# A change to a kernel

A Trainium2 kernel in raw Bass. Each change is traced through the code before it is run; then its result is given, and at the end why.

## The inputs

From the reference program:

~~~python
kernel_name = 'mk_gnn_resnorm_d1_gnn_r8_f1b6d4'
~~~

The reference program's inputs, by name, type and shape:

~~~text
x: float32 [6250, 128]
src: int32 [200000]
dst: int32 [200000]
L0_gnn_Wq: float32 [2, 128, 128]
L0_gnn_bq: float32 [2, 128]
L0_gnn_Wk: float32 [2, 128, 128]
L0_gnn_bk: float32 [2, 128]
L0_gnn_Wv: float32 [2, 128, 128]
L0_gnn_bv: float32 [2, 128]
L0_gnn_Wo: float32 [2, 128, 128]
L0_gnn_bo: float32 [2, 128]
L0_gnn_Wpos: float32 [2, 128, 128]
L0_gnn_bpos: float32 [2, 128]
L0_gnn_Wdeg: float32 [2, 1, 128]
L0_gnn_bdeg: float32 [2, 128]
L0_gnn_ln1_g: float32 [2, 128]
L0_gnn_ln1_b: float32 [2, 128]
L0_gnn_ln2_g: float32 [2, 128]
L0_gnn_ln2_b: float32 [2, 128]
L0_gnn_W1: float32 [2, 128, 512]
L0_gnn_b1: float32 [2, 512]
L0_gnn_W2: float32 [2, 512, 128]
L0_gnn_b2: float32 [2, 128]
~~~

## The kernel

This version passes the check below. Parts that the changes do not touch are left out, as marked.

~~~python
from contextlib import ExitStack
import concourse.bass as bass
from concourse import mybir
ALU = mybir.AluOpType
ACT = mybir.ActivationFunctionType
AX_X = mybir.AxisListType.X
F32 = mybir.dt.float32
I32 = mybir.dt.int32
BF16 = mybir.dt.bfloat16
U8 = mybir.dt.uint8
P = 128
N, D, H, L, FF, E = 6250, 128, 8, 2, 512, 200000
HD = D // H
NT = -(-N // P)
NP = NT * P
LAST = N - (NT - 1) * P
T = 8
CH = T * P
# ... lines 19 to 31 stand in the diff
WORK = 5
CPT = -(-P * E // (N * CH))
LAG = 1
# ... lines 35 to 41 stand in the diff
TABLES = "natural_log_exp_and_others"
NODE_SLOT = 2 * CPT - 1
# ... lines 44 to 58 left out
def graph_transformer(nc, x, src, dst, Wq, bq, Wk, bk, Wv, bv, Wo, bo, Wpos, bpos, Wdeg, bdeg,
                      ln1_g, ln1_b, ln2_g, ln2_b, W1, b1, W2, b2, out):
    with ExitStack() as ctx:
        def sb(name, shape, dt=F32):
            return ctx.enter_context(nc.sbuf_tensor(name, shape, dt))
        def semaphore(name):
# ... lines 65 to 79 stand in the diff
        att_clip = sb("att_clip", [P, T, H])
        work = sb("work", [P, WORK, 5 * P + QKV + MW + 32])
        w_qkv = sb("w_qkv", [P, L, QKV])
        b_qkv = sb("b_qkv", [P, L, QKV])
        w_pos = sb("w_pos", [P, L, D])
# ... lines 85 to 89 left out
        cols = sb("cols", [P, L, 8 + FC])
        rows = sb("rows", [1, L, 2, D])
        zero_rows = sb("zero_rows", [QROWS - NP, D])
        ident = sb("ident", [P, P])
        down = sb("down", [P, P])
        up = sb("up", [P, P])
        ones = sb("ones", [P, P])
# ... lines 97 to 102 left out
        any_win = sb("any_win", [P, 2], I32)
        any_base = sb("any_base", [P, 1])
        win_rows = sb("win_rows", [1, NW, 2], I32)
# ... lines 106 to 120 stand in the diff
        msg = [scratch[:, 5 * CH + i * T * MW:5 * CH + (i + 1) * T * MW].rearrange("p (t m) -> p t m", t=T)
               for i in range(2)]
        accf = acc[:].rearrange("p w m -> p (w m)")
        in_acc = NW * MW // QKV
# ... lines 125 to 159 stand in the diff
        x_padded, digits_ready = semaphore("x_padded"), semaphore("digits_ready")
# ... lines 161 to 180 stand in the diff
        kv_out = [semaphore(f"kv_out{i}") for i in range(WORK)]
        q_out = [semaphore(f"q_out{i}") for i in range(WORK)]
        rows_out = [semaphore(f"rows_out{i}") for i in range(WORK)]
        own_step, own_score, own_exp, own_msg = (semaphore(f"own_{n}") for n in ("step", "score", "exp", "msg"))
        node_mm = {name: semaphore(f"node_{name}") for name in BANKED.values()}
        den_step, mean_ready, mean_col, res_added = (semaphore(n) for n in ("den_step", "mean_ready", "mean_col", "res_added"))
        stat_step, stat_ready, norm_step, norm_ready, norm_row = (
            semaphore(n) for n in ("stat_step", "stat_ready", "norm_step", "norm_ready", "norm_row"))
        hidden_ready, gelu_ready, ff_added, acc_cleared = (
            semaphore(n) for n in ("hidden_ready", "gelu_ready", "ff_added", "acc_cleared"))
        next_ready, deg_scaled, pos_ready, qkv_ready, x_added = (
            semaphore(n) for n in ("next_ready", "deg_scaled", "pos_ready", "qkv_ready", "x_added"))
# ... lines 193 to 201 left out
        def ws(j):
            w = work[:, j % WORK, :]
            o = 5 * P + QKV
            return (w[:, 0:P], w[:, P:2 * P], w[:, 2 * P:6 * P], w[:, 5 * P:o], w[:, o:o + MW], w[:, o + MW:o + MW + 32])
        def real(j):
# ... lines 207 to 214 stand in the diff
            def const(to, what):
                e.dma_start(to, what, allow_slow_non_contiguous=True).then_inc(weights_in, 16)
            for l in range(L):
                for i, (W, b) in enumerate(((Wq, bq), (Wk, bk), (Wv, bv))):
# ... lines 219 to 242 left out
        def wait_tables(e, l, of):
            if l == 0:
                for queue in range(2):
                    e.wait_ge(tables_out[2 * of + queue], 16 * len([g for g in groups if g[0] % 2 == queue]))
# ... lines 247 to 257 stand in the diff
                e.wait_ge(spread, n - 1)
            w = e.value_load(window[0:1, c:c + 1], min_val=0, max_val=NW - 1)
            e.dma_start(q_win[:, n % 2, :], q_table[l][bass.ds(w * HALF, P), :]).then_inc(q_in[n % 2], 16)
        def node_sync(e, l, j, k):
# ... lines 262 to 280 left out
            elif k == 24:
                e.wait_ge(qkv_ready, j + 1)
                e.dma_start(kv_table[l + 1][tile, :], qkv[:, D:QKV]).then_inc(kv_out[s], 16)
                e.dma_start(q_table[l + 1][tile, :], qkv[:, 0:D]).then_inc(q_out[s], 16)
        def all_written(e):
            for s in range(WORK):
# ... lines 287 to 314 stand in the diff
        def hist_product(e, s):
            e.wait_ge(hist_hot, 2 * s + 2)
            for k in range(HG):
# ... lines 318 to 320 left out
        def early_tensor(e, i):
            if i < NT:
# ... lines 323 to 379 stand in the diff
            for t in range(T):
                m = e.matmul(edge_sum, hot[n % 2][:, t, :], msg[n % 2][:, t, :], start=t == 0, stop=t == T - 1)
            m.then_inc(edge_summed, 1)
        def node_tensor(e, l, j, k, chunks):
            if k not in BANKED:
                return
            name = BANKED[k]
# ... lines 387 to 394 stand in the diff
                e.wait_ge(own_msg, nth(l, j, ""))
                if chunks:
# ... lines 397 to 430 left out
            elif name == "pos":
# ... lines 432 to 434 left out
                e.matmul(ps[:, 0:P], g[0:NT, 0:D], deg_zT[:], start=False, stop=True).then_inc(done, 1)
            elif name == "qkv":
                e.wait_ge(pos_ready, j + 1)
                e.matmul(ps[:, 0:QKV], row, w_qkv[:, l + 1, :], start=True, stop=True).then_inc(done, 1)
# ... lines 439 to 473 stand in the diff
                        allow_slow_non_contiguous=True).then_inc(bounds_in, 16)
            e.dma_start(last_i[0:1, NC - 1:NC], dst[E - 1:E].rearrange("(a b) -> a b", a=1)).then_inc(bounds_in, 16)
            e.wait_ge(pool_step, 8)
            for l in range(L):
# ... lines 478 to 510 stand in the diff
                      for at, i in ((9, 0), (16, 1)) if k == at]
        row_order = [(l, j, i) for l in range(L) for slot in node_steps(l) for j, k in slot
# ... lines 513 to 532 left out
        def node_scalar(e, l, j, k):
# ... lines 534 to 548 left out
            elif k == 12:
                e.wait_ge(node_mm["hidden_t"], i)
                e.activation(col, ps("hidden_t")[:, 0:P], ACT.Identity, scale=cols[:, l, 4:5],
                             bias=cols[:, l, 5:6]).then_inc(hidden_ready, 1)
            elif k == 14:
                e.wait_ge(node_mm["ff_in"], i)
                for f in range(FC):
                    a = e.activation(g[:, f * P:(f + 1) * P], ps("ff_in")[:, f * P:(f + 1) * P], ACT.Gelu,
                                     bias=cols[:, l, 8 + f:9 + f])
# ... lines 558 to 563 left out
            elif k == 19:
                e.wait_ge(node_mm["next_t"], j + 1)
                e.activation(col, ps("next_t")[:, 0:P], ACT.Identity, scale=cols[:, l + 1, 2:3],
                             bias=cols[:, l + 1, 3:4]).then_inc(next_ready, 1)
            elif k == 20:
                e.wait_ge(node_mm["ff_out"], i)
                e.activation(g[0:NT, 0:D], w_deg[:], ACT.Copy, scale=ident[0:NT, j:j + 1]).then_inc(deg_scaled, 1)
            elif k == 22:
                e.wait_ge(node_mm["pos"], j + 1)
                e.activation(row, ps("pos")[:, 0:P], ACT.Identity, bias=cols[:, l + 1, 6:7]).then_inc(pos_ready, 1)
        def scalar_edges(e):
# ... lines 575 to 588 stand in the diff
            def __init__(self, engine, sem, n=0):
# ... lines 590 to 594 left out
        def rsqrt(e, step, v, y, t):
            step(e.tensor_scalar, t.bitcast(I32), v.bitcast(I32), 1, None, ALU.logical_shift_right)
            step(e.tensor_scalar, y.bitcast(I32), t.bitcast(I32), -1.0, RSQRT_MAGIC, ALU.mult, ALU.add)
            for _ in range(NEWTON):
                step(e.tensor_tensor, t, y, y, ALU.mult)
                step(e.tensor_tensor, t, t, v, ALU.mult)
                step(e.tensor_scalar, t, t, -0.5, 1.5, ALU.mult, ALU.add)
                step(e.tensor_tensor, y, y, t, ALU.mult)
        def hist_step(e, s):
# ... lines 604 to 620 stand in the diff
            step(e.tensor_copy, wide, passes[:])
            step(e.tensor_scalar, passes[:], wide, 1.0, None, ALU.add)
            step(e.tensor_scalar, one_row[:, 1, :], wide, 1.0, None, ALU.add)
# ... lines 624 to 627 left out
            step(e.tensor_scalar, late, iota[0:1, 0:len(turns)], float(P), float(P), ALU.mult, ALU.add)
            step(e.tensor_tensor, late, first_i[:, CPT + LAG:NC:CPT], late, ALU.is_lt)
            step(e.tensor_reduce, one_row[:, 2, 1:2], late, AX_X, ALU.add)
# ... lines 631 to 661 stand in the diff
            step(e.tensor_tensor, w_pos[:], w_pos[:], ident[:].unsqueeze(1).to_broadcast([P, L, P]), ALU.add)
            e.tensor_tensor(cols[:, :, 6:7], cols[:, :, 0:1], cols[:, :, 1:2], ALU.add).then_inc(weights_ready, 1)
            e.tensor_scalar(work[:, 0, 0:P], ones[:], cols[:, 0, 7:8], None, ALU.mult).then_inc(wdeg_ready, 1)
# ... lines 665 to 675 left out
            step(e.tensor_tensor, shift0, mv[:, :, 0], rstd0, ALU.mult)
            e.tensor_scalar(shift0, shift0, -1.0, None, ALU.mult).then_inc(first_stats, 1)
            e.wait_ge(wz_sum, 1)
# ... lines 679 to 713 stand in the diff
            e.wait_ge(deg_ready, 1)
            e.memset(accf, 0.0).then_inc(acc_zero, 1)
        def make_products(e, l, c):
            n = l * NC + c
            e.wait_ge(spread, n + 1)
# ... lines 719 to 721 left out
            e.tensor_tensor(prod.rearrange("p (t d) -> p t d", t=T), q_edge[n % 2].rearrange("p (t d) -> p t d", t=T),
                            kv_ring[:, n % RING_KV, :, 0:D], ALU.mult).then_inc(prod_ready, 1)
        def make_scores(e, l, c):
# ... lines 725 to 731 stand in the diff
            e.wait_ge(score_raw, n + 1)
            e.tensor_tensor(att_ok[:], raw_att, raw_att, ALU.is_equal).then_inc(score_mid, 1)
# ... lines 734 to 752 stand in the diff
            row = acc[:, bass.ds(w, 1), :].rearrange("p a m -> p (a m)")
            e.wait_ge(edge_summed, n + 1)
# ... lines 755 to 764 left out
        def node_vector(e, l, j, k):
# ... lines 766 to 807 left out
            elif k == 17:
                e.wait_ge(norm_ready, norms(l, j, 1))
                to = row if l + 1 < L else col
                e.tensor_scalar(to, x_all[:, j, :], tiny[:, 6:7], tiny[:, 9:10], ALU.subtract, ALU.mult).then_inc(norm_row, 1)
            elif k == 24:
                e.wait_ge(node_mm["qkv"], j + 1)
                e.tensor_tensor(qkv, ps("qkv")[:, 0:QKV], b_qkv[:, l + 1, :], ALU.add).then_inc(qkv_ready, 1)
# ... lines 815 to 828 stand in the diff
                        make_messages(e, l, c)
# ... lines 830 to 833 left out
        def pool_first(e):
# ... lines 835 to 844 left out
            e.iota(win_rows[:, :, 1], pattern=[[1, NW]], base=0, channel_multiplier=0).then_inc(pool_step, 1)
            for j in range(NT):
                row = first_qkv(j, j + 1)[:, 0, :]
                e.wait_ge(early_copy, j + 1)
                e.tensor_tensor(row, row, b_qkv[:, 0, :], ALU.add).then_inc(early_qkv, 1)
# ... lines 850 to 855 stand in the diff
                e.wait_ge(msg_ready, n - RING_KV + 1)
            for t in range(T):
                e.indirect_dma_start(kv_ring[:, n % RING_KV, t, :], None, kv_table[l],
# ... lines 859 to 866 stand in the diff
                    gather(e, l, c)
# ... lines 868 to 875 left out
        def general_loads(e, l):
            n = general_n["sync"]
            window_number = e.alloc_register(f"window_number{l}")
            with e.Fori(0, NC) as c:
# ... lines 880 to 883 left out
                with e.Fori(0, count):
                    e.wait_ge(g_dve, e.snap(n) * DVE_OPS + 1)
                    w = e.snap(window_number, min_val=0, max_val=NW - 1)
                    edges = bass.ds(chunk * CH, CH)
# ... lines 888 to 1041 left out
~~~

## The check

Each version is built for the chip and then run in the instruction-level simulator with its race detector on. The run must end, and the outputs must be finite and agree with the reference within bounds. A version can fail by a data race, a semaphore race, a deadlock, NaN or inf, wrong values, a read of memory that it has not written, or a refusal by the build. The simulator fills memory that was never written with NaN and refuses most reads of bytes that still belong to an earlier tile. The race detector takes semaphore waits and drains, with what follows from them, as order. Queue order serves between TensorE's matmuls and transposes, except in the row-tile case below; on another engine it does not order a compute instruction's write after an earlier compute instruction's read, whatever the distance. It also counts as data races, when nothing orders them, two engines on one PSUM bank and 32-partition quadrant, reads included; two matmuls from different row tiles of one tiling mode into one bank and quadrant; and two Pool instructions in which different Q7 cores both read or both write the same 16 partitions, the cores being counted from each operand's start partition. A wait on an engine's compute instruction covers its earlier compute instructions. Most reads of SBUF or PSUM bytes last written under another tensor's name are refused, padding included.

## Change 1, to the kernel above

~~~diff
--- before.py
+++ after.py
@@ -19,13 +19,17 @@
 NC = -(-E // CH)
 EP = NC * CH
 HALF = P // 2
+SEG = 2 * CH
+NS = EP // SEG
+DIST = 5
 NW = (N - 1) // HALF + 1
 QROWS = (NW - 1) * HALF + P
 MW = D + H
 FC = FF // P
 QKV = 3 * D
 FAR = 1 << 14
-OUTSIDE = 255
+OUTSIDE = 255.0
+ROWS = 3
 LIMIT = 50.0
 EPS = 1e-5
 RING_KV = 4
@@ -35,7 +39,6 @@
 HG = 32
 HSTEPS = NC * T // HG
 HEAD_START = 8
-PLAN_AT = 24
 OUT_TILES = 6
 NEWTON = 3
 RSQRT_MAGIC = float(0x5F3759DF)
@@ -65,15 +68,16 @@
             return ctx.enter_context(nc.semaphore(name))
         kv_table = [nc.dram_tensor(f"kv_table{l}", [NP, 2 * D], F32).ap() for l in range(L)]
         q_table = [nc.dram_tensor(f"q_table{l}", [QROWS, D], F32).ap() for l in range(L)]
-        rel_table = nc.dram_tensor("rel_table", [EP], U8).ap()
+        plan_table = nc.dram_tensor("plan_table", [3, EP], BF16).ap()
         win_table = nc.dram_tensor("win_table", [NW, 2], I32).ap()
         x_all = sb("x_all", [P, NT, D])
         acc = sb("acc", [P, NW, MW])
         kv_ring = sb("kv_ring", [P, RING_KV, T, 2 * D])
         scratch = sb("scratch", [P, 5 * CH + 2 * T * MW])
         src_idx = sb("src_idx", [P, NC * T], I32)
-        rel = sb("rel", [P, NC, T], U8)
-        rel_b = sb("rel_b", [P, 2, CH], U8)
+        plan_mem = sb("plan_mem", [P, ROWS, CH], BF16)
+        plan = plan_mem[0:DIST]
+        place = sb("place", [DIST, P], BF16)
         q_win = sb("q_win", [P, 2, D])
         att = sb("att", [P, 2, T, H])
         att_ok = sb("att_ok", [P, T, H])
@@ -106,15 +110,15 @@
         iota_i = sb("iota_i", [P, P], I32)
         iota = sb("iota", [P, P])
         part = sb("part", [P, 1])
-        neg_part = sb("neg_part", [P, 1])
         small = sb("small", [P, 2])
         window = sb("window", [1, NC], I32)
         deg_z = sb("deg_z", [P, NT])
         deg_zT = sb("deg_zT", [NT, P])
-        by_chunk = sb("by_chunk", [1, 8, NC])
+        by_chunk = sb("by_chunk", [1, 7, NC])
         first_i, last_i, base_i = (by_chunk[:, i, :].bitcast(I32) for i in range(3))
-        base = by_chunk[:, 3, :]
-        one_row = by_chunk[:, 4:8, :]
+        one_row = by_chunk[:, 3:7, :]
+        seg_base = sb("seg_base", [P, 4])
+        place_cols = sb("place_cols", [P, 2 * DIST])
         hot = [scratch[:, i * CH:(i + 1) * CH].rearrange("p (t j) -> p t j", t=T) for i in range(2)]
         hotT = [scratch[:, (2 + i) * CH:(3 + i) * CH] for i in range(2)]
         prod = scratch[:, 4 * CH:5 * CH]
@@ -125,35 +129,46 @@
         def first_qkv(lo, hi):
             mem, first = (accf, 0) if lo < in_acc else (scratch, in_acc)
             return mem[:, (lo - first) * QKV:(hi - first) * QKV].rearrange("p (j n) -> p j n", n=QKV)
+        src_hi = plan_mem[:].rearrange("p r e -> p (r e)")[:, 0:NC * T]
         spare = scratch[:, (NT - in_acc) * QKV:]
         src_lo = spare[:, 0:NC * T // 2].bitcast(BF16)
         stat = spare[:, NC * T // 2:NC * T // 2 + 14 * NT]
         deg_w = stat[:, 0:6 * NT]
-        hist = kv_ring[:].rearrange("p a b c -> p (a b c)").bitcast(BF16)
-        n_lo, n_hi = HALF * HG, NP // HALF * HG
-        hist_lo = [hist[:, i * n_lo:(i + 1) * n_lo].rearrange("p (v g) -> p v g", g=HG) for i in range(2)]
-        hist_hi = [hist[:, 2 * n_lo + i * n_hi:2 * n_lo + (i + 1) * n_hi].rearrange("p (v g) -> p v g", g=HG)
-                   for i in range(2)]
-        iota_rep = hist[:, 2 * (n_lo + n_hi):2 * n_lo + 3 * n_hi].rearrange("p (v g) -> p v g", g=HG)
-        src_hi = hist[:, 2 * n_lo + 3 * n_hi:2 * n_lo + 3 * n_hi + NC * T]
-        src_digits = [hist[:, 2 * i * NC * T:2 * (i + 1) * NC * T].bitcast(I32) for i in range(2)]
-        dst_i = src_idx[:].rearrange("p (c t) -> p c t", t=T)
         raw = stat[:, 0:6 * NT].rearrange("p (j s) -> p j s", s=6)
         mv = stat[:, 6 * NT:8 * NT].rearrange("p (j s) -> p j s", s=2)
         var0, rstd0, tmp0, shift0 = (stat[:, (8 + i) * NT:(9 + i) * NT] for i in range(4))
         valid, deg, dev, sq, one = (deg_w[:, i * NT:(i + 1) * NT] for i in range(5))
-        halves = stat[0:HALF, 12 * NT:14 * NT]
+        hist = kv_ring[:].rearrange("p a b c -> p (a b c)").bitcast(BF16)
+        n_lo, n_hi = P * HG, NT * HG
+        hist_lo = [hist[:, i * n_lo:(i + 1) * n_lo].rearrange("p (v g) -> p v g", g=HG) for i in range(2)]
+        hist_hi = [hist[:, 2 * n_lo + i * n_hi:2 * n_lo + (i + 1) * n_hi].rearrange("p (v g) -> p v g", g=HG)
+                   for i in range(2)]
+        iota_rep = hist[:, 2 * (n_lo + n_hi):3 * n_lo + 2 * n_hi].rearrange("p (v g) -> p v g", g=HG)
+        src_digits = [hist[:, 2 * i * NC * T:2 * (i + 1) * NC * T].bitcast(I32) for i in range(2)]
+        early = work[:].rearrange("p s n -> p (s n)")
+        early_rows, early_cols = ([early[:, (2 * i + k) * P:(2 * i + k + 1) * P] for i in range(WORK)] for k in range(2))
+        free = WORK * 2 * P
+        edge_r = early[0:NS, free:free + SEG]
+        plan_r, plan_h = (early[0:NS, free + SEG + i * CH:free + SEG + (i + 1) * CH].bitcast(BF16) for i in range(2))
+        seg_dst = scratch[0:NS, 0:SEG].bitcast(I32)
+        seg_src = scratch[0:NS, SEG:2 * SEG]
+        plan_l = scratch[0:NS, 2 * SEG:2 * SEG + CH].bitcast(BF16)
         psum = ctx.enter_context(nc.psum_tensor("psum", [P, 8, 512], F32))
         q_edge = [psum[:, 2 * i:2 * i + 2, :].rearrange("p b n -> p (b n)") for i in range(2)]
+        ex = [psum[:, 2 * i, 0:T * H].rearrange("p (t h) -> p t h", t=T) for i in range(2)]
         edge_sum = psum[:, 4, 0:MW]
-        counts = psum[0:HALF, 6, 0:NP // HALF]
+        apart = psum[:, 5, :]
+        counts = psum[:, 6, 0:NT]
         total = psum[:, 7, 0:1]
         def node_bank(m):
-            return psum[:, 5 + m % 3, :]
+            return psum[:, 6 + m % 2, :]
         bank_use, bank_order = node_banks()
         weights_in, x_in = semaphore("weights_in"), semaphore("x_in")
-        src_any_in, dst_in, src_in = semaphore("src_any_in"), semaphore("dst_in"), semaphore("src_in")
-        bounds_in, rel_out = semaphore("bounds_in"), semaphore("rel_out")
+        src_any_in, seg_dst_in, seg_src_in = semaphore("src_any_in"), semaphore("seg_dst_in"), semaphore("seg_src_in")
+        bounds_in, plan_out = semaphore("bounds_in"), semaphore("plan_out")
+        seg_float, seg_turned, idx_ready = semaphore("seg_float"), semaphore("seg_turned"), semaphore("idx_ready")
+        place_made, place_turned, place_ready = (semaphore(f"place_{n}") for n in ("made", "turned", "ready"))
+        edge_ready, part_cast = semaphore("edge_ready"), semaphore("part_cast")
         zero_out, win_out = semaphore("zero_out"), semaphore("win_out")
         tables_out = [semaphore(f"tables_out{i}") for i in range(4)]
         pool_step, dve_step = semaphore("pool_step"), semaphore("dve_step")
@@ -161,20 +176,19 @@
         hist_hot, hist_sum = semaphore("hist_hot"), semaphore("hist_sum")
         weights_ready, first_stats = semaphore("weights_ready"), semaphore("first_stats")
         wdeg_ready, wz_sum, wz_ready = semaphore("wdeg_ready"), semaphore("wz_sum"), semaphore("wz_ready")
-        base_ready, base_spread, rel_ready = semaphore("base_ready"), semaphore("base_spread"), semaphore("rel_ready")
         plan_ready = semaphore("plan_ready")
         early_norm, early_t, early_h, early_pos, early_row, early_mm, early_copy, early_qkv = (
             semaphore(f"early_{n}") for n in ("norm", "t", "h", "pos", "row", "mm", "copy", "qkv"))
         deg_ask, deg_got, deg_ready = semaphore("deg_ask"), semaphore("deg_got"), semaphore("deg_ready")
         first_rows, acc_zero = semaphore("first_rows"), semaphore("acc_zero")
         gathered = [semaphore(f"gathered{i}") for i in range(RING_KV)]
-        rel_in = [semaphore(f"rel_in{i}") for i in range(2)]
+        plan_in = [semaphore(f"plan_in{i}") for i in range(ROWS)]
+        plan_ones = semaphore("plan_ones")
         q_in = [semaphore(f"q_in{i}") for i in range(2)]
-        hotT_half, hotT_ready = semaphore("hotT_half"), semaphore("hotT_ready")
-        hot_ready, spread = semaphore("hot_ready"), semaphore("spread")
+        apart_made, apart_read, spread = semaphore("apart_made"), semaphore("apart_read"), semaphore("spread")
         prod_ready, score_raw, score_mid, score_ready = (
             semaphore(n) for n in ("prod_ready", "score_raw", "score_mid", "score_ready"))
-        exp_ready, msg_ready = semaphore("exp_ready"), semaphore("msg_ready")
+        exp_ready, den_ready, msg_ready = semaphore("exp_ready"), semaphore("den_ready"), semaphore("msg_ready")
         edge_summed, acc_added = semaphore("edge_summed"), semaphore("acc_added")
         own_in = [semaphore(f"own_in{i}") for i in range(WORK)]
         x_again = [semaphore(f"x_again{i}") for i in range(WORK)]
@@ -207,8 +221,15 @@
             return P if j < NT - 1 else LAST
         def heads(ap):
             return ap.rearrange("p (h d) -> p h d", d=HD)
+        def turn_fill(n, h):
+            l, c = divmod(n, NC)
+            return 4 * NC * l + h + (4 * c - 2 if c else 0)
+        def hot_fill(n, h):
+            l, c = divmod(n, NC)
+            return 4 * NC * l + h + (4 * c + 4 if c < NC - 1 else 4 * c + 2)
         def sync_first(e):
             e.dma_start(src_idx[:], src.rearrange("(p k) -> p k", p=P)).then_inc(src_any_in, 16)
+            e.dma_start(seg_src.bitcast(I32), src.rearrange("(p k) -> p k", p=NS)).then_inc(seg_src_in, 16)
             e.dma_start(x_all[:, 0:NT - 1, :], x[0:(NT - 1) * P, :].rearrange("(j p) f -> p j f", p=P)).then_inc(x_in, 16)
             e.wait_ge(x_padded, 1)
             e.dma_start(x_all[0:LAST, NT - 1, :], x[(NT - 1) * P:N, :]).then_inc(x_in, 16)
@@ -247,11 +268,11 @@
             else:
                 for s in range(WORK):
                     e.wait_ge((kv_out, q_out)[of][s], 16 * layer_uses(s))
-        def load_rel(e, l, c):
-            n = l * NC + c
-            if n >= 2:
-                e.wait_ge(hotT_half, n - 1)
-            e.dma_start(rel_b[:, n % 2, :], rel_table[c * CH:(c + 1) * CH].partition_broadcast(P)).then_inc(rel_in[n % 2], 16)
+        def load_plan(e, l, c):
+            n = l * NC + c
+            if n >= ROWS:
+                e.wait_ge(apart_made, hot_fill(l * NC + c - ROWS, T // 4 - 1) + 1)
+            e.dma_start(plan[0:3, n % ROWS, :], plan_table[:, c * CH:(c + 1) * CH]).then_inc(plan_in[n % ROWS], 16)
         def load_queries(e, l, c):
             n = l * NC + c
             if n >= 2:
@@ -287,28 +308,29 @@
                 e.wait_ge(rows_out[s], 16 * layer_uses(s))
                 e.wait_ge(kv_out[s], 16 * layer_uses(s))
                 e.wait_ge(q_out[s], 16 * layer_uses(s))
-            e.wait_ge(rel_out, 16)
+            e.wait_ge(plan_out, 48)
             e.wait_ge(zero_out, 16 * L)
             e.wait_ge(win_out, 16)
         def sync_edges(e):
-            e.wait_ge(rel_out, 16)
+            e.wait_ge(plan_out, 48)
+            e.wait_ge(plan_ones, 1)
             e.wait_ge(zero_out, 16 * L)
             for l in range(L):
+                for c in range(ROWS):
+                    load_plan(e, l, c)
                 wait_tables(e, l, 0)
                 wait_tables(e, l, 1)
                 slots = node_steps(l)
                 for c in range(2):
-                    load_rel(e, l, c)
                     load_queries(e, l, c)
-                for c in range(2, 4):
-                    load_rel(e, l, c)
-                load_queries(e, l, 2)
                 for u in range(max(2 * NC, len(slots))):
                     c = u // 2
-                    if u % 2 == 0 and c + 3 < NC:
-                        load_queries(e, l, c + 3)
-                    if u % 2 == 0 and c + 4 < NC:
-                        load_rel(e, l, c + 4)
+                    if u % 2 == 0 and c + 2 < NC:
+                        load_queries(e, l, c + 2)
+                    if u % 2 == 1 and c + 1 + ROWS < NC:
+                        load_plan(e, l, c + 1 + ROWS)
+                    if u == 0:
+                        load_plan(e, l, ROWS)
                     for j, k in slots[u] if u < len(slots) else []:
                         node_sync(e, l, j, k)
             all_written(e)
@@ -323,57 +345,79 @@
                 e.wait_ge(early_norm, i + 1)
                 if i >= 2:
                     e.wait_ge(early_h, i - 1)
-                e.transpose(psum[:, i % 2, 0:P], ws(i)[0], ident[:]).then_inc(early_t, 1)
+                e.transpose(psum[:, i % 2, 0:P], early_rows[i % WORK], ident[:]).then_inc(early_t, 1)
             if 0 <= i - 1 < NT:
                 j = i - 1
                 e.wait_ge(early_h, j + 1)
                 if j >= 1:
                     e.wait_ge(early_row, j)
-                e.matmul(psum[:, 2, 0:P], w_pos[:, 0, :], ws(j)[1], start=True, stop=True).then_inc(early_pos, 1)
+                e.matmul(psum[:, 2, 0:P], w_pos[:, 0, :], early_cols[j % WORK], start=True, stop=True).then_inc(early_pos, 1)
             if 0 <= i - 2 < NT:
                 j = i - 2
                 e.wait_ge(early_row, j + 1)
                 if j >= 2:
                     e.wait_ge(early_copy, j - 1)
-                e.matmul(psum[:, 3 + j % 2, 0:QKV], ws(j)[0], w_qkv[:, 0, :], start=True, stop=True).then_inc(early_mm, 1)
+                e.matmul(psum[:, 3 + j % 2, 0:QKV], early_rows[j % WORK], w_qkv[:, 0, :], start=True, stop=True).then_inc(early_mm, 1)
         def tensor_first(e):
+            e.wait_ge(pool_step, 3)
+            e.wait_ge(place_made, 1)
+            e.transpose(psum[0:DIST, 7, 0:P], place_cols[:, 0:DIST], ident[:]).then_inc(place_turned, 1)
+            e.wait_ge(seg_float, 1)
+            for g in range(4):
+                for i in range(4):
+                    m = e.transpose(psum[:, (0, 1, 3, 4)[g], i * NS:(i + 1) * NS],
+                                    seg_src.rearrange("q (h p t) -> q h t p", h=2, t=T)[:, g // 2, 4 * (g % 2) + i, :],
+                                    ident[0:NS, 0:NS])
+                m.then_inc(seg_turned, 1)
             e.wait_ge(digits_ready, 4)
             for s in range(HEAD_START):
                 hist_product(e, s)
             e.wait_ge(wdeg_ready, 1)
+            e.wait_ge(place_ready, 1)
             e.matmul(psum[:, 7, 0:QKV], work[:, 0, 0:P], w_qkv[:, 0, :], start=True, stop=True).then_inc(wz_sum, 1)
             e.wait_ge(pool_step, 5)
+            e.wait_ge(idx_ready, 4)
             for i in range(NT + 2):
                 if HEAD_START + i < HSTEPS:
                     hist_product(e, HEAD_START + i)
-                if i == PLAN_AT - HEAD_START:
-                    e.wait_ge(base_ready, 1)
-                    e.wait_ge(wz_ready, 1)
-                    e.matmul(psum[:, 7, 0:NC], ones[0:1, :], base, start=True, stop=True).then_inc(base_spread, 1)
                 early_tensor(e, i)
             e.wait_ge(deg_ask, 1)
-            split = halves.rearrange("p (j h) -> p j h", h=2)
-            e.matmul(psum[:, 7, 0:NT], ident[0:HALF, :], split[:, :, 0], start=True, stop=False)
-            e.matmul(psum[:, 7, 0:NT], up[0:HALF, :], split[:, :, 1], start=False, stop=True).then_inc(deg_got, 1)
+            e.matmul(total, ones[:], one[:, 0:1], start=True, stop=True).then_inc(deg_got, 1)
             e.wait_ge(deg_ask, 2)
-            e.matmul(total, ones[:], one[:, 0:1], start=True, stop=True).then_inc(deg_got, 1)
+            e.matmul(total, ones[:], one[:, 2:3], start=True, stop=True).then_inc(deg_got, 1)
             e.wait_ge(deg_ask, 3)
-            e.matmul(total, ones[:], one[:, 2:3], start=True, stop=True).then_inc(deg_got, 1)
-            e.wait_ge(deg_ask, 4)
             e.transpose(psum[0:NT, 7, 0:P], deg_z[:], ident[:]).then_inc(deg_got, 1)
+        def place_by_edge(e, l, c):
+            n = l * NC + c
+            e.wait_ge(plan_in[n % ROWS], 16 * (n // ROWS + 1))
+            for h in range(2):
+                k = turn_fill(n, h)
+                if k > 0:
+                    e.wait_ge(apart_read, k)
+                e.matmul(apart, place[:], plan[:, n % ROWS, h * 512:(h + 1) * 512], start=True, stop=True).then_inc(apart_made, 1)
+        def edge_by_place(e, l, c, h):
+            n = l * NC + c
+            k = hot_fill(n, h)
+            e.wait_ge(plan_in[n % ROWS], 16 * (n // ROWS + 1))
+            e.wait_ge(apart_read, k)
+            edges = plan[:, n % ROWS, :].rearrange("r (p t) -> r t p", t=T)
+            for t in range(4):
+                m = e.matmul(apart[:, t * P:(t + 1) * P], edges[:, 4 * h + t, :], place[:], start=True, stop=True)
+            m.then_inc(apart_made, 1)
         def spread_queries(e, l, c):
             n = l * NC + c
-            e.wait_ge(hotT_ready, n + 1)
+            e.wait_ge(apart_read, turn_fill(n, 1) + 1)
             e.wait_ge(q_in[n % 2], 16 * (n // 2 + 1))
             if n >= 2:
-                e.wait_ge(prod_ready, n - 1)
+                e.wait_ge(msg_ready, n - 1)
             hT = hotT[n % 2].rearrange("p (m t) -> p m t", t=T)
             for t in range(T):
                 m = e.matmul(q_edge[n % 2][:, t * P:(t + 1) * P], hT[:, :, t], q_win[:, n % 2, :], start=True, stop=True)
             m.then_inc(spread, 1)
         def sum_edges(e, l, c):
             n = l * NC + c
-            e.wait_ge(hot_ready, n + 1)
+            e.wait_ge(apart_read, hot_fill(n, 1) + 1)
+            e.wait_ge(den_ready, n + 1)
             e.wait_ge(msg_ready, n + 1)
             if n >= 1:
                 e.wait_ge(acc_added, n)
@@ -387,8 +431,8 @@
             m = bank_use[l, j, name]
             ps = node_bank(m)
             row, col, g, qkv, own, tiny = ws(j)
-            if m >= 3:
-                of_l, of_j, of = bank_order[m - 3]
+            if m >= 2:
+                of_l, of_j, of = bank_order[m - 2]
                 e.wait_ge(bank_read[of], nth(of_l, of_j, of))
             done = node_mm[name]
             if name == "sums":
@@ -439,35 +483,48 @@
         def tensor_edges(e):
             for l in range(L):
                 slots = node_steps(l)
+                place_by_edge(e, l, 0)
+                place_by_edge(e, l, 1)
+                edge_by_place(e, l, 0, 0)
+                edge_by_place(e, l, 0, 1)
                 spread_queries(e, l, 0)
                 for u in range(max(2 * NC, len(slots))):
                     c = u // 2
-                    if u % 2 == 0 and c + 1 < NC:
-                        spread_queries(e, l, c + 1)
-                    if u % 2 == 1 and c < NC:
-                        sum_edges(e, l, c)
+                    if u % 2 == 0:
+                        if c + 1 < NC:
+                            spread_queries(e, l, c + 1)
+                        if c + 2 < NC:
+                            place_by_edge(e, l, c + 2)
+                    else:
+                        if c + 1 < NC:
+                            edge_by_place(e, l, c + 1, 0)
+                        if c < NC:
+                            sum_edges(e, l, c)
+                        if c + 1 < NC:
+                            edge_by_place(e, l, c + 1, 1)
                     for j, k in slots[u] if u < len(slots) else []:
                         node_tensor(e, l, j, k, True)
         def early_scalar(e, i):
             if i < NT:
                 if i >= WORK:
                     e.wait_ge(early_copy, i - WORK + 1)
-                e.activation(ws(i)[0], x_all[:, i, :], ACT.Identity, scale=rstd0[:, i:i + 1],
+                e.activation(early_rows[i % WORK], x_all[:, i, :], ACT.Identity, scale=rstd0[:, i:i + 1],
                              bias=shift0[:, i:i + 1]).then_inc(early_norm, 1)
             if 0 <= i - 1 < NT:
                 j = i - 1
                 e.wait_ge(early_t, j + 1)
-                e.activation(ws(j)[1], psum[:, j % 2, 0:P], ACT.Identity, scale=cols[:, 0, 2:3],
+                e.activation(early_cols[j % WORK], psum[:, j % 2, 0:P], ACT.Identity, scale=cols[:, 0, 2:3],
                              bias=cols[:, 0, 3:4]).then_inc(early_h, 1)
             if 0 <= i - 2 < NT:
                 j = i - 2
                 e.wait_ge(early_pos, j + 1)
-                e.activation(ws(j)[0], psum[:, 2, 0:P], ACT.Identity, bias=cols[:, 0, 6:7]).then_inc(early_row, 1)
+                e.activation(early_rows[j % WORK], psum[:, 2, 0:P], ACT.Identity, bias=cols[:, 0, 6:7]).then_inc(early_row, 1)
             if 0 <= i - 3 < NT:
                 j = i - 3
                 e.wait_ge(early_mm, j + 1)
                 e.copy(first_qkv(j, j + 1)[:, 0, :], psum[:, 3 + j % 2, 0:QKV]).then_inc(early_copy, 1)
         def scalar_first(e):
+            e.dma_start(seg_dst, dst.rearrange("(p k) -> p k", p=NS)).then_inc(seg_dst_in, 16)
             chunks = dst.rearrange("(a c n) -> a c n", a=1, n=CH)
             e.dma_start(first_i[0:1, :].unsqueeze(2), chunks[:, :, 0:1], allow_slow_non_contiguous=True).then_inc(bounds_in, 16)
             e.dma_start(last_i[0:1, 0:NC - 1].unsqueeze(2), chunks[:, 0:NC - 1, CH - 1:CH],
@@ -478,33 +535,53 @@
                 e.dma_start(q_table[l][NP:QROWS, :], zero_rows[:]).then_inc(zero_out, 16)
             e.wait_ge(pool_step, 10)
             e.dma_start(win_table.rearrange("(a w) b -> a w b", a=1), win_rows[:]).then_inc(win_out, 16)
-            e.wait_ge(digits_ready, 4)
-            e.dma_start(dst_i, dst.rearrange("(c p t) -> p c t", p=P, t=T)).then_inc(dst_in, 16)
+            e.wait_ge(seg_src_in, 16)
+            e.copy(seg_src, seg_src.bitcast(I32)).then_inc(seg_float, 1)
+            e.wait_ge(place_turned, 1)
+            e.copy(place[:], psum[0:DIST, 7, 0:P]).then_inc(place_ready, 1)
+            e.wait_ge(digits_ready, 2)
+            for g in range(4):
+                e.wait_ge(seg_turned, g + 1)
+                h, t = g // 2, 4 * (g % 2)
+                e.copy(src_idx[:].rearrange("p (q h t) -> p h t q", h=2, t=T)[:, h, t:t + 4, :],
+                       psum[:, (0, 1, 3, 4)[g], 0:4 * NS].rearrange("p (t q) -> p t q", t=4)).then_inc(idx_ready, 1)
+            e.wait_ge(edge_ready, 1)
+            e.copy(plan_r, edge_r).then_inc(part_cast, 1)
+            e.wait_ge(edge_ready, 3)
+            e.copy(plan_l, seg_dst).then_inc(part_cast, 1)
+            e.copy(plan_h, edge_r.bitcast(I32)).then_inc(part_cast, 1)
+            e.wait_ge(part_cast, 3)
+            for i, part_of in enumerate((plan_h, plan_l, plan_r)):
+                e.dma_start(plan_table[i].rearrange("(p k) -> p k", p=NS), part_of).then_inc(plan_out, 16)
             e.wait_ge(first_stats, 1)
             e.wait_ge(weights_ready, 1)
             e.wait_ge(wz_ready, 1)
             for i in range(NT + 3):
+                if i - 3 == in_acc:
+                    e.wait_ge(plan_out, 48)
                 early_scalar(e, i)
-                if i == PLAN_AT - HEAD_START + 1:
-                    e.wait_ge(rel_ready, 1)
-                    e.dma_start(rel_table.rearrange("(c p t) -> p c t", p=P, t=T), rel[:],
-                                allow_slow_non_contiguous=True).then_inc(rel_out, 16)
-                    e.dma_start(dst_i, src.rearrange("(c p t) -> p c t", p=P, t=T)).then_inc(src_in, 16)
             first_tables(e, 1)
-        def make_hotT(e, l, c):
-            n = l * NC + c
-            e.wait_ge(rel_in[n % 2], 16 * (n // 2 + 1))
+        def make_turn(e, l, c):
+            n = l * NC + c
             if n >= 2:
                 e.wait_ge(spread, n - 1)
-            e.activation(hotT[n % 2], rel_b[:, n % 2, :], ACT.Abs, bias=neg_part[:]).then_inc(hotT_half, 1)
-            e.wait_ge(hotT_half, n + 1)
-            e.activation(hotT[n % 2], hotT[n % 2], ACT.Relu, bias=1.0, scale=-1.0).then_inc(hotT_ready, 1)
+            for h in range(2):
+                e.wait_ge(apart_made, turn_fill(n, h) + 1)
+                e.activation(hotT[n % 2][:, h * 512:(h + 1) * 512], apart, ACT.Relu, bias=1.0, scale=-1.0).then_inc(apart_read, 1)
+        def make_hot(e, l, c, h):
+            n = l * NC + c
+            if n >= 2 and h == 0:
+                e.wait_ge(edge_summed, n - 1)
+            e.wait_ge(apart_made, hot_fill(n, h) + 1)
+            e.activation(hot[n % 2][:, 4 * h:4 * h + 4, :], apart.rearrange("p (t j) -> p t j", t=4), ACT.Relu,
+                         bias=1.0, scale=-1.0).then_inc(apart_read, 1)
         def make_exp(e, l, c):
             n = l * NC + c
             e.wait_ge(score_ready, n + 1)
+            e.activation(ex[n % 2], att[:, n % 2], ACT.Exp).then_inc(exp_ready, 1)
             if n >= 2:
                 e.wait_ge(edge_summed, n - 1)
-            e.activation(msg[n % 2][:, :, D:MW], att[:, n % 2], ACT.Exp).then_inc(exp_ready, 1)
+            e.activation(msg[n % 2][:, :, D:MW], att[:, n % 2], ACT.Exp).then_inc(den_ready, 1)
         def norms(l, j, i):
             return norm_order.index((l, j, i)) + 1
         norm_order = [(l, j, i) for l in range(L) for slot in node_steps(l) for j, k in slot
@@ -575,14 +652,23 @@
             for l in range(L):
                 slots = node_steps(l)
                 e.preload_act_table_set(TABLES)
-                for c in range(2):
-                    make_hotT(e, l, c)
+                if l == 0:
+                    wait_tables(e, 0, 0)
+                    wait_tables(e, 0, 1)
+                make_turn(e, l, 0)
+                make_turn(e, l, 1)
+                make_hot(e, l, 0, 0)
+                make_hot(e, l, 0, 1)
                 for u in range(max(2 * NC, len(slots))):
                     c = u // 2
-                    if u % 2 == 0 and c < NC:
-                        make_exp(e, l, c)
-                    if u % 2 == 0 and c + 2 < NC:
-                        make_hotT(e, l, c + 2)
+                    if u % 2 == 0:
+                        if c < NC:
+                            make_exp(e, l, c)
+                        if c + 2 < NC:
+                            make_turn(e, l, c + 2)
+                    elif c + 1 < NC:
+                        make_hot(e, l, c + 1, 0)
+                        make_hot(e, l, c + 1, 1)
                     for j, k in slots[u] if u < len(slots) else []:
                         node_scalar(e, l, j, k)
         class Steps:
@@ -604,17 +690,15 @@
             g = slice(s * HG, (s + 1) * HG)
             if s >= 2:
                 e.wait_ge(hist_sum, s - 1)
-            e.tensor_tensor(hist_lo[s % 2], src_lo[:, g].unsqueeze(1).to_broadcast([P, HALF, HG]), iota_rep[:, 0:HALF, :],
+            e.tensor_tensor(hist_lo[s % 2], src_lo[:, g].unsqueeze(1).to_broadcast([P, P, HG]), iota_rep,
                             ALU.is_equal).then_inc(hist_hot, 1)
-            e.tensor_tensor(hist_hi[s % 2], src_hi[:, g].unsqueeze(1).to_broadcast([P, NP // HALF, HG]), iota_rep,
+            e.tensor_tensor(hist_hi[s % 2], src_hi[:, g].unsqueeze(1).to_broadcast([P, NT, HG]), iota_rep[:, 0:NT, :],
                             ALU.is_equal).then_inc(hist_hot, 1)
         def plan_chunks(e, step):
             shift = HALF.bit_length() - 1
             e.wait_ge(bounds_in, 48)
             step(e.tensor_scalar, window[:], first_i, shift, None, ALU.logical_shift_right)
             step(e.tensor_scalar, base_i, window[:], shift, None, ALU.logical_shift_left)
-            e.tensor_copy(base, base_i).then_inc(base_ready, 1)
-            e.wait_ge(base_ready, 1)
             step(e.tensor_tensor, passes[:], last_i, base_i, ALU.subtract)
             step(e.tensor_scalar, passes[:], passes[:], P.bit_length() - 1, None, ALU.logical_shift_right)
             wide = one_row[:, 0, :]
@@ -631,31 +715,52 @@
             step(e.scalar_tensor_tensor, out=one_row[:, 2, 2:3], in0=one_row[:, 2, 0:1], scalar=-float(NC),
                  in1=one_row[:, 2, 1:2], op0=ALU.add, op1=ALU.add)
             e.tensor_copy(irregular[:], one_row[:, 2, 2:3]).then_inc(plan_ready, 1)
-            whole = src_idx[:].bitcast(F32)
-            e.wait_ge(dst_in, 16)
-            e.wait_ge(base_spread, 1)
-            step(e.tensor_tensor, whole.rearrange("p (c t) -> p c t", t=T), dst_i,
-                 psum[:, 7, 0:NC].unsqueeze(2).to_broadcast([P, NC, T]), ALU.subtract)
-            e.tensor_scalar(rel[:].rearrange("p c t -> p (c t)"), whole, float(OUTSIDE), None, ALU.min).then_inc(rel_ready, 1)
+        def plan_edges(e, step):
+            shift = HALF.bit_length() - 1
+            first = seg_base[0:NS, 0:2]
+            e.wait_ge(seg_dst_in, 16)
+            step(e.tensor_scalar, first.bitcast(I32), seg_dst[:, ::CH], shift, None, ALU.logical_shift_right)
+            step(e.tensor_scalar, first.bitcast(I32), first.bitcast(I32), shift, None, ALU.logical_shift_left)
+            step(e.tensor_copy, seg_base[0:NS, 2:4], first.bitcast(I32))
+            for h in range(2):
+                step(e.tensor_scalar, edge_r[:, h * CH:(h + 1) * CH], seg_dst[:, h * CH:(h + 1) * CH],
+                     seg_base[0:NS, 2 + h:3 + h], OUTSIDE, ALU.subtract, ALU.min)
+            e.tensor_tensor(seg_dst, edge_r, edge_r, ALU.mult).then_inc(edge_ready, 1)
+            e.wait_ge(edge_ready, 1)
+            e.wait_ge(part_cast, 1)
+            e.tensor_scalar(edge_r.bitcast(I32), seg_dst, 8, None, ALU.logical_shift_right).then_inc(edge_ready, 1)
+            e.wait_ge(edge_ready, 2)
+            e.tensor_scalar(seg_dst, seg_dst, 255, None, ALU.bitwise_and).then_inc(edge_ready, 1)
+        def plan_places(e, step):
+            square, digit = (place_cols[:, DIST + i:DIST + i + 1] for i in range(2))
+            step(e.tensor_scalar, place_cols[:, 0:2], ones[:, 0:2], 256.0, None, ALU.mult)
+            step(e.tensor_scalar, place_cols[:, 1:2], ones[:, 0:1], 1.0, None, ALU.mult)
+            step(e.tensor_scalar, place_cols[:, 2:3], part[:], -2.0, None, ALU.mult)
+            step(e.tensor_tensor, square.bitcast(I32), part[:], part[:], ALU.mult)
+            step(e.tensor_scalar, digit.bitcast(I32), square.bitcast(I32), 255, None, ALU.bitwise_and)
+            step(e.tensor_copy, place_cols[:, 4:5], digit.bitcast(I32))
+            step(e.tensor_tensor, digit.bitcast(I32), square.bitcast(I32), digit.bitcast(I32), ALU.subtract)
+            e.tensor_copy(place_cols[:, 3:4], digit.bitcast(I32)).then_inc(place_made, 1)
         def vector_first(e):
             step = Steps(e, dve_step)
             e.memset(x_all[:, NT - 1, :], 0.0).then_inc(x_padded, 1)
-            e.wait_ge(pool_step, 1)
+            e.wait_ge(pool_step, 5)
             step(e.tensor_copy, iota[:], iota_i[:])
-            step(e.tensor_copy, iota_rep, iota_i[:, 0:NP // HALF].unsqueeze(2).to_broadcast([P, NP // HALF, HG]))
-            e.wait_ge(pool_step, 5)
             step(e.tensor_tensor, wz[:, 0:P], iota[:], ident[:], ALU.mult)
             step(e.tensor_reduce, part[:], wz[:, 0:P], AX_X, ALU.add)
-            step(e.tensor_scalar, neg_part[:], part[:], -1.0, None, ALU.mult)
+            plan_places(e, step)
             e.wait_ge(src_any_in, 16)
-            e.tensor_scalar(src_digits[0], src_idx[:], HALF - 1, None, ALU.bitwise_and).then_inc(digits_ready, 1)
-            e.tensor_scalar(src_digits[1], src_idx[:], HALF.bit_length() - 1, None, ALU.logical_shift_right).then_inc(digits_ready, 1)
+            e.tensor_scalar(src_digits[0], src_idx[:], P - 1, None, ALU.bitwise_and).then_inc(digits_ready, 1)
+            e.tensor_scalar(src_digits[1], src_idx[:], P.bit_length() - 1, None, ALU.logical_shift_right).then_inc(digits_ready, 1)
             e.wait_ge(digits_ready, 2)
             e.tensor_copy(src_lo, src_digits[0]).then_inc(digits_ready, 1)
             e.tensor_copy(src_hi, src_digits[1]).then_inc(digits_ready, 1)
             e.wait_ge(digits_ready, 4)
+            step(e.tensor_copy, iota_rep, iota_i[:].unsqueeze(2).to_broadcast([P, P, HG]))
             for s in range(HEAD_START):
                 hist_step(e, s)
+                if s == 2:
+                    plan_edges(e, step)
             e.wait_ge(weights_in, N_WEIGHTS)
             step(e.tensor_scalar, w_qkv[:, :, 0:D], w_qkv[:, :, 0:D], HD ** -0.5, None, ALU.mult)
             step(e.tensor_scalar, b_qkv[:, :, 0:D], b_qkv[:, :, 0:D], HD ** -0.5, None, ALU.mult)
@@ -679,35 +784,33 @@
             e.tensor_copy(wz[:], psum[:, 7, 0:QKV]).then_inc(wz_ready, 1)
             for s in range(HEAD_START, HSTEPS):
                 hist_step(e, s)
-                if s == PLAN_AT:
+                if s == HEAD_START:
                     plan_chunks(e, step)
             e.wait_ge(hist_sum, HSTEPS)
+            e.wait_ge(pool_step, 11)
             e.wait_ge(early_norm, NT)
-            e.tensor_copy(halves, counts).then_inc(deg_ask, 1)
+            step(e.scalar_tensor_tensor, out=deg, in0=counts, scalar=1.0, in1=valid, op0=ALU.add, op1=ALU.mult)
+            e.tensor_reduce(one[:, 0:1], deg, AX_X, ALU.add).then_inc(deg_ask, 1)
             e.wait_ge(deg_got, 1)
-            e.wait_ge(pool_step, 11)
-            step(e.scalar_tensor_tensor, out=deg, in0=psum[:, 7, 0:NT], scalar=1.0, in1=valid, op0=ALU.add, op1=ALU.mult)
-            e.tensor_reduce(one[:, 0:1], deg, AX_X, ALU.add).then_inc(deg_ask, 1)
-            e.wait_ge(deg_got, 2)
             step(e.tensor_scalar, one[:, 1:2], total, -1.0 / N, None, ALU.mult)
             step(e.scalar_tensor_tensor, out=dev, in0=deg, scalar=one[:, 1:2], in1=valid, op0=ALU.add, op1=ALU.mult)
             step(e.tensor_tensor, sq, dev, dev, ALU.mult)
             e.tensor_reduce(one[:, 2:3], sq, AX_X, ALU.add).then_inc(deg_ask, 1)
-            e.wait_ge(deg_got, 3)
+            e.wait_ge(deg_got, 2)
             step(e.tensor_scalar, one[:, 3:4], total, 1.0 / (N - 1), None, ALU.mult)
             rsqrt(e, step, one[:, 3:4], one[:, 4:5], one[:, 5:6])
             step(e.tensor_scalar, one[:, 6:7], one[:, 4:5], one[:, 3:4], 1e-6, ALU.mult, ALU.add)
             step(e.reciprocal, one[:, 7:8], one[:, 6:7])
             e.tensor_scalar(deg_z[:], dev, one[:, 7:8], None, ALU.mult).then_inc(deg_ask, 1)
-            e.wait_ge(deg_got, 4)
-            e.tensor_copy(deg_zT[:], psum[0:NT, 7, 0:P]).then_inc(deg_ready, 1)
-            e.wait_ge(deg_ask, 4)
+            e.wait_ge(deg_ask, 3)
             e.wait_ge(early_qkv, NT)
             for i, to, columns, n, lo, hi in table_parts:
                 for j in range(lo, hi):
                     row = first_qkv(j, j + 1)[:, 0, columns]
                     e.scalar_tensor_tensor(out=row, in0=wz[:, columns], scalar=deg_z[:, j:j + 1], in1=row,
                                            op0=ALU.mult, op1=ALU.add).then_inc(first_rows, 1)
+            e.wait_ge(deg_got, 3)
+            e.tensor_copy(deg_zT[:], psum[0:NT, 7, 0:P]).then_inc(deg_ready, 1)
             for of in range(2):
                 wait_tables(e, 0, of)
             e.wait_ge(first_rows, 2 * NT)
@@ -725,7 +828,7 @@
             n = l * NC + c
             raw_att = att[:, n % 2]
             if n >= 2:
-                e.wait_ge(exp_ready, n - 1)
+                e.wait_ge(den_ready, n - 1)
             e.wait_ge(prod_ready, n + 1)
             e.tensor_reduce(raw_att.rearrange("p t h -> p (t h)"), prod.rearrange("p (g d) -> p g d", d=HD), AX_X,
                             ALU.add).then_inc(score_raw, 1)
@@ -734,19 +837,15 @@
             e.tensor_scalar(att_clip[:], raw_att, -LIMIT, LIMIT, ALU.max, ALU.min).then_inc(score_mid, 1)
             e.wait_ge(score_mid, 2 * n + 2)
             e.tensor_tensor(raw_att, att_clip[:], att_ok[:], ALU.mult).then_inc(score_ready, 1)
-        def make_hot(e, l, c):
-            n = l * NC + c
+        def make_messages(e, l, c):
+            n = l * NC + c
+            m = msg[n % 2]
+            e.wait_ge(exp_ready, n + 1)
             if n >= 2:
                 e.wait_ge(edge_summed, n - 1)
-            e.tensor_tensor(hot[n % 2], rel[:, c, :].unsqueeze(2).to_broadcast([P, T, P]),
-                            iota[:].unsqueeze(1).to_broadcast([P, T, P]), ALU.is_equal).then_inc(hot_ready, 1)
-        def make_messages(e, l, c):
-            n = l * NC + c
-            m = msg[n % 2]
-            e.wait_ge(exp_ready, n + 1)
             e.tensor_tensor(m[:, :, 0:D].rearrange("p t (h d) -> p t h d", d=HD),
                             kv_ring[:, n % RING_KV, :, D:2 * D].rearrange("p t (h d) -> p t h d", d=HD),
-                            m[:, :, D:MW].unsqueeze(3).to_broadcast([P, T, H, HD]), ALU.mult).then_inc(msg_ready, 1)
+                            ex[n % 2].unsqueeze(3).to_broadcast([P, T, H, HD]), ALU.mult).then_inc(msg_ready, 1)
         def add_sums(e, l, c, cleared):
             n = l * NC + c
             w = e.value_load(window[0:1, c:c + 1], min_val=0, max_val=NW - 1)
@@ -815,14 +914,11 @@
         def vector_edges(e):
             for l in range(L):
                 slots = node_steps(l)
-                make_hot(e, l, 0)
                 for u in range(max(2 * NC, len(slots))):
                     c = u // 2
                     if u % 2 == 0 and c < NC:
                         make_products(e, l, c)
                         make_scores(e, l, c)
-                        if c + 1 < NC:
-                            make_hot(e, l, c + 1)
                     elif c < NC:
                         if c > 0:
                             add_sums(e, l, c - 1, NT if l > 0 and c == 1 else 0)
@@ -850,6 +946,8 @@
             e.wait_ge(early_norm, NT)
             e.affine_select(out=valid, in_=ones[:, 0:NT], pattern=[[-P, NT]], compare_op=ALU.is_ge, fill=0.0, base=N - 1,
                             channel_multiplier=-1).then_inc(pool_step, 1)
+            e.wait_ge(deg_ask, 1)
+            e.memset(plan, 1.0).then_inc(plan_ones, 1)
         def gather(e, l, c):
             n = l * NC + c
             if n >= RING_KV:
@@ -859,8 +957,7 @@
                                      bass.IndirectOffsetOnAxis(ap=src_idx[:, c * T + t:c * T + t + 1], axis=0)
                                      ).then_inc(gathered[n % RING_KV], 16)
         def pool_edges(e):
-            e.wait_ge(src_in, 16)
-            e.wait_ge(deg_got, 1)
+            e.wait_ge(idx_ready, 4)
             for l in range(L):
                 wait_tables(e, l, 0)
                 for c in range(NC):
~~~

### Trace

1. Diff, hunk by hunk.
- Constants: SEG 2048, NS 98, DIST 5, ROWS 3; PLAN_AT goes.
- Tensors: `plan_table` (bf16 DRAM), `plan_mem`, `place`, `seg_base`, `place_cols` arrive; `rel`, `rel_b`, `neg_part` and one `by_chunk` row go.
- Views: `src_hi` moves to `plan_mem`; histogram digits become 128 by 49; `early_rows`, `early_cols`, `edge_r`, `plan_r`, `plan_h` lie in `work`; `seg_dst`, `seg_src`, `plan_l` lie in `scratch`.
- PSUM: `ex` in banks 0 and 2, `apart` in bank 5, `node_bank` in 6 and 7.
- Semaphores: plan, seg, place, apart and `den_ready` are added.
- Sync: plan loads replace rel loads, and queries are loaded one chunk later.
- PE: transposes of src, `place_by_edge`, `edge_by_place`.
- ScalarE: casts, `make_turn`, `make_hot`, a second exp.
- VectorE: `plan_edges`, `plan_places`, a shorter degree chain; `make_hot` is removed.
- Pool: memset of `plan`; gather waits on `idx_ready`.

2. Sizes. NC=196, EP=200704=98*2048, NT=49, NW=98. `hist` needs 2*(4096+1568)+4096=15424 of 16384 bf16. `in_acc`=13328//384=34, so `spare` starts at 15*384=5760, above the end of `plan_l` at 5120. In `work` the views end at 1280+2048+1024+1024=5376 of 5960. SBUF growth is 6144+256+56, less 1568+2048+784+4, about 2 KiB. Some allocations are left out, so the total cannot be formed.

3. Does the arithmetic give a one-hot? The columns of `place` are 256, 1, -2p, p²-(p²&255), p²&255. The rows of `plan` are r²>>8, r²&255, r, 1, 1. The sum is (r-p)². With r at most 255, every entry has at most eight significant bits, exact in bf16, and the products accumulate in fp32. `ACT.Relu, bias=1.0, scale=-1.0` gives 1 at r=p and 0 elsewhere. r comes from `seg_dst[:, ::CH]`, one base per chunk, chunks 2q and 2q+1 on partition q.

4. In-place steps in `plan_edges`. `edge_r` becomes r²>>8 only after `e.wait_ge(part_cast, 1)`, hence after the scalar cast to `plan_r`. The mask on `seg_dst` waits `edge_ready` 2, and ScalarE reads both after 3. The table DMAs wait `part_cast` 3. Closed.

5. Source indices. Partition q column (h p t) is edge q*2048+h*1024+p*8+t. Four transposes of [98,128] fill 392 columns of one bank. ScalarE writes column q*16+h*8+t, which is c*T+t for c=2q+h. Values near 6250 are exact in fp32. The overwrite of `src_idx` waits `digits_ready` 2, after both digit reads. Gathers wait `idx_ready` 4.

6. Early PSUM. Bank 7 holds `place` transposed; the wz product waits `place_ready`. Banks 0, 1, 3, 4 are read before `idx_ready` 4, which PE awaits before `early_tensor`. `counts` in bank 6 is read after `hist_sum` HSTEPS. Each new write of `total` follows a `deg_ask` raised after the previous read. Bank 5 is untouched until the edges.

7. Early SBUF. Could `first_qkv` 34 overwrite `seg_dst` or `plan_l` while DMA reads? `if i - 3 == in_acc: e.wait_ge(plan_out, 48)` stands before that copy. `early_rows[0]` holds the wdeg operand, and ScalarE waits `wz_ready`. `src_hi` shares `plan_mem` with the plan; the memset waits `deg_ask` 1, after the last histogram read, and the loads wait `plan_ones`. Rows 3 and 4 therefore hold ones before PE reads them, ordered through `plan_in`.

8. Startup cycle? `hist_step(2)` needs `hist_sum` 1, hence PE past `seg_turned`, hence `seg_float`, which needs only DMA and pool steps. `place_turned` needs `place_made`, issued earlier. `plan_edges` at s=2 then meets ScalarE at `edge_ready` 1. Pool issues step 11 before waiting `deg_ask` 1, which VectorE needs in that order. No cycle in printed lines.

9. Fill numbers of `apart`. PE order: chunk 0 turn 0,1; chunk 1 turn 2,3; chunk 0 hot 4,5; u=0 turn(2) 6,7; u=1 hot(1) 8,9; u=2 turn(3) 10,11; hot(2) 12,13. `turn_fill`: 0, 2, 6, 10. `hot_fill`: 4, 8, 12. At the end turn(195)=778, hot(194)=780, and hot(195)=4*195+2=782, so the layer ends at 784=4*NC, the next layer's offset. ScalarE reads in the same order. Each fill waits for the previous read, so bank 5 never has two engines.

10. Steady-state deadlock, slot 2c. PE spreads c+1, needing messages c-1 from slot 2c-1, then place(c+2), needing ScalarE past exp(c) and spread(c). exp(c) needs scores c, from spread(c). In slot 2c+1 hot(c+1,0) needs sum(c-1), done; sum(c) needs messages c; VectorE adds c-1 first. Sync at 2c+1 loads plan c+4 after fill hot(c+1,1) of the same slot. At u=0 it loads 3 after fill 5. At layer 1 n=196 waits hot_fill(193,1), already made. No cycle.

11. Is the plan slot free? `load_plan` n reuses the slot of n-3 and waits for its second hot fill, the last PE read of that slot. `place_by_edge` came earlier on PE.

12. `ex` inside `q_edge`. ScalarE writes bank 2*(n%2) after `score_ready` n+1, so the product has read it. PE is then on n+1 in the other pair. Spread n+2 waits `msg_ready` n+1, covering VectorE's read of `ex`. The second exp writes `msg` after `edge_summed` n-1, and `make_messages` carries the same wait. `make_scores` waits `den_ready`, the later reader of `att`. `sum_edges` waits `den_ready`, `msg_ready` and the hot read. VectorE takes one PSUM input here.

13. Scratch at layer 0. hotT lies over the first QKV rows that table DMAs read; ScalarE waits both `wait_tables`, and its own DMAs were issued before. Layer 1 relies on `spread` and `edge_summed`.

14. Matmul forms. K=5 at partition 0, N=512 fp32 is one bank. Four `start=True` groups in one bank use disjoint columns and accumulate nothing, which the Trainium skill's PSUM page allows, since `first_mm` clears bits, not data.

15. Node banks. Product m waits for the reader of m-2. Printed readers wait right after their products (12, 14, 19, 22, 24). The full BANKED spacing and `node_steps` are left out, so a slot with three open products cannot be excluded. The general path is left out too.

16. Weighing. No printed line fails. The riskiest access is `ex` in the banks of `q_edge`, closed by `e.wait_ge(msg_ready, n - 1)` in `spread_queries`. The residual doubt is the two-bank node ring and space. The forecast is a pass.

Verdict before the run: it passes the check (chance of passing: 77 in 100).

### Result

The version passed the check. It also gave the right result on a Trainium2 chip.

## Why change 1 passed

A near version failed with a data race:

~~~text
RaceCondition: Single-core race (core 0)
WRITE(work) without proper synchronization with prior op READ(work) that updates plan_out to 48, but this WRITE only waited on plan_out >= 0. The prior op is SDMA packets on HWDGE queue of Activation (qActDynamicHW) engines 0,1,2,3,4,5,6,7,8,9,10,11,12,13 (#9 on engine 0).
Prior Instruction I-33923 : ACT DMACopy out=[dt.bfloat16@plan_table_set+401408:[[2048, 98], [1, 2048]]] in=[dt.bfloat16@work_set+6656:[[11920, 98], [1, 2048]]] queue=qActDynamicHW mode=Copy oob_is_err=True cce_op=AluOpType.bypass single_packet=False ant_dge_precooked=True  update:S[plan_out]+=16
[cut]
~~~

From that version to this one (the hunks that bear on the fault; 4 others are left out):

~~~diff
--- before.py
+++ after.py
@@ -147,4 +147,5 @@
         src_digits = [hist[:, 2 * i * NC * T:2 * (i + 1) * NC * T].bitcast(I32) for i in range(2)]
         early = work[:].rearrange("p s n -> p (s n)")
+        early_rows, early_cols = ([early[:, (2 * i + k) * P:(2 * i + k + 1) * P] for i in range(WORK)] for k in range(2))
         free = WORK * 2 * P
         edge_r = early[0:NS, free:free + SEG]
@@ -508,15 +509,15 @@
                 if i >= WORK:
                     e.wait_ge(early_copy, i - WORK + 1)
-                e.activation(ws(i)[0], x_all[:, i, :], ACT.Identity, scale=rstd0[:, i:i + 1],
+                e.activation(early_rows[i % WORK], x_all[:, i, :], ACT.Identity, scale=rstd0[:, i:i + 1],
                              bias=shift0[:, i:i + 1]).then_inc(early_norm, 1)
             if 0 <= i - 1 < NT:
                 j = i - 1
                 e.wait_ge(early_t, j + 1)
-                e.activation(ws(j)[1], psum[:, j % 2, 0:P], ACT.Identity, scale=cols[:, 0, 2:3],
+                e.activation(early_cols[j % WORK], psum[:, j % 2, 0:P], ACT.Identity, scale=cols[:, 0, 2:3],
                              bias=cols[:, 0, 3:4]).then_inc(early_h, 1)
             if 0 <= i - 2 < NT:
                 j = i - 2
                 e.wait_ge(early_pos, j + 1)
-                e.activation(ws(j)[0], psum[:, 2, 0:P], ACT.Identity, bias=cols[:, 0, 6:7]).then_inc(early_row, 1)
+                e.activation(early_rows[j % WORK], psum[:, 2, 0:P], ACT.Identity, bias=cols[:, 0, 6:7]).then_inc(early_row, 1)
             if 0 <= i - 3 < NT:
                 j = i - 3
~~~

The easiest break is in `work`. `plan_r` and `plan_h` are read by the `plan_table` DMAs while the early pipeline already runs. ScalarE issues those DMAs, then waits only `first_stats`, `weights_ready` and `wz_ready`. Its `plan_out` wait stands at `if i - 3 == in_acc`, long after the first tiles.

The definition of `early_rows, early_cols` packs ten P-wide blocks into floats 0 to 1280, and `free = WORK * 2 * P` starts `edge_r` exactly there. `plan_r` is 3328 to 4352, `plan_h` 4352 to 5376.

The near version wrote `ws(i)[0]` and `ws(j)[1]`, whose slots are 1192 floats apart. Slot 3 covers 3576 to 3832, inside `plan_r`; slot 4 covers 4768 to 5024, inside `plan_h`. The message's DMA reads `work_set+6656` in bf16, float 3328, and writes `plan_table_set+401408`, row 2: this is `plan_r`. Its reported write "only waited on plan_out >= 0". The writer is cut off; likely it is an early ScalarE activation into slot 3.

The deciding rule comes from the message and the DMA skill page: issuing a DMA does not order the engine's later compute writes after it, and its full semaphore count shows that it has finished.

The trace in hindsight. The forecast was right, but no step closed the place where the near version broke. Step 2 gave the end of the views in `work`, 5376 of 5960, without comparing `early_rows` and `early_cols` with `plan_r` and `plan_h`. Step 7 checked `plan_out` only for the `scratch` overwrite at tile 34, and in `work` only the wdeg operand. Step 16 ranked `ex` as riskiest; its wait is sound, yet the `work` layout carried the nearer danger.

Steps 2 and 15 rested on left-out lines, as did the general path. The pass settles the space doubt, and in the simulator the node ring for this input; the chip run gave the right result.

To carry over. When DMA sources are carved out of a work buffer whose slots are already in use before the DMA's completion wait, compute the start and end of each slot written meanwhile and compare it with each source. A total that fits does not show that they are disjoint.
